# Scalar-engine activation-table preloading through a small scratch tile, at kernel start and around the last batch's statistics

A Trainium2 kernel in raw Bass, reviewed for correctness before it was run.

## The reference

~~~python
import numpy as np
import jax
import jax.numpy as jnp
def _softmax(x, axis=-1):
    return jax.nn.softmax(x, axis=axis)
def _gelu(x):
    return jax.nn.gelu(x, approximate=True)
def _silu(x):
    return jax.nn.silu(x)
def _sigmoid(x):
    return jax.nn.sigmoid(x)
def _layernorm(x, axis=-1, eps=1e-05):
    m = jnp.mean(x, axis=axis, keepdims=True)
    v = jnp.var(x, axis=axis, keepdims=True)
    return (x - m) / jnp.sqrt(v + eps)
def _scatter_add(tgt, idx, src, axis=0):
    return tgt.at[idx].add(src)
def _segment_sum(src, seg, n):
    return jax.ops.segment_sum(src, seg, n)
kernel_name = 'mk_lm_tower_d1_tok_ids4096_r4_5703ee'
def setup_inputs(seed: int=0):
    np.random.seed(seed)
    _w = jnp.asarray
    def _rec_inputs():
        import jax
        import jax.numpy as jnp
        _rk = jax.random.key(seed)
        x = jax.random.randint(jax.random.fold_in(_rk, 1), (4, 512), 0, 50399, jnp.int32)
        return x
    x = _rec_inputs()
    def _L0_tok_setup():
        import jax, jax.numpy as jnp
        import numpy as np
        SHARDS = 8
        VOCAB = 12600
        VS = VOCAB // SHARDS
        D = 1024
        SEQ = 512
        B = 4
        key = jax.random.key(seed)
        k1, k2, k3 = jax.random.split(key, 3)
        x = jax.random.randint(k1, (B, SEQ), 0, VOCAB, dtype=jnp.int32)
        kernel = jax.random.normal(k2, (SHARDS, VS, D), jnp.float32) * (1.0 / np.sqrt(VOCAB))
        bias = jnp.zeros((D,), jnp.float32)
        pos_emb = jax.random.normal(k3, (SEQ, D), jnp.float32) * 0.02
        return {'x': x, 'kernel': kernel, 'bias': bias, 'pos_emb': pos_emb}
    _L0_tok_all = _L0_tok_setup()
    _L0_tok_in = {k: v for k, v in _L0_tok_all.items() if k in ('kernel', 'bias', 'pos_emb')}
    del _L0_tok_all
    def _L0_attn_setup():
        import jax, jax.numpy as jnp
        import numpy as np
        B, S, EMB = (2, 512, 1024)
        NHEADS, KVHEADS, HEAD_D = (32, 8, 128)
        SPLITS = (NHEADS * HEAD_D, KVHEADS * HEAD_D, KVHEADS * HEAD_D)
        key = jax.random.key(seed)
        k1, k2, k3 = jax.random.split(key, 3)
        q = jax.random.normal(k1, (B, S, EMB), dtype=jnp.float32)
        w_qkv = jax.random.normal(k2, (sum(SPLITS), EMB), dtype=jnp.float32) * 0.02
        w_dense = jax.random.normal(k3, (EMB, NHEADS * HEAD_D), dtype=jnp.float32) * 0.02
        return {'q': q, 'w_qkv': w_qkv, 'w_dense': w_dense}
    _L0_attn_all = _L0_attn_setup()
    _L0_attn_in = {k: v for k, v in _L0_attn_all.items() if k in ('w_qkv', 'w_dense')}
    del _L0_attn_all
    def _L0_ffn_setup():
        import jax, jax.numpy as jnp
        import numpy as np
        B, L, H, Dh, M = (4, 512, 16, 64, 256)
        D = H * Dh
        key = jax.random.key(seed)
        kx, ku, kd, kp = jax.random.split(key, 4)
        x = jax.random.normal(kx, (B, L, D), dtype=jnp.float32)
        up = jax.random.normal(ku, (H, Dh, M), dtype=jnp.float32)
        down = jax.random.normal(kd, (H, M, Dh), dtype=jnp.float32)
        perm = jax.random.permutation(kp, D)
        return {'x': x, 'up': up, 'down': down, 'perm': perm}
    _L0_ffn_all = _L0_ffn_setup()
    _L0_ffn_in = {k: v for k, v in _L0_ffn_all.items() if k in ('up', 'down', 'perm')}
    del _L0_ffn_all
    return {'x': x, 'L0_tok_kernel': _L0_tok_in['kernel'], 'L0_tok_bias': _L0_tok_in['bias'], 'L0_tok_pos_emb': _L0_tok_in['pos_emb'], 'L0_attn_w_qkv': _L0_attn_in['w_qkv'], 'L0_attn_w_dense': _L0_attn_in['w_dense'], 'L0_ffn_up': _L0_ffn_in['up'], 'L0_ffn_down': _L0_ffn_in['down'], 'L0_ffn_perm': _L0_ffn_in['perm']}
def reference(x, L0_tok_kernel, L0_tok_bias, L0_tok_pos_emb, L0_attn_w_qkv, L0_attn_w_dense, L0_ffn_up, L0_ffn_down, L0_ffn_perm):
    import jax
    import jax.numpy as jnp
    def _L0_tok_ref(x, kernel, bias, pos_emb):
        import jax, jax.numpy as jnp
        import numpy as np
        SHARDS = 8
        VOCAB = 12600
        VS = VOCAB // SHARDS
        D = 1024
        SEQ = 512
        B = 4
        shards, vs, d = kernel.shape
        starts = jnp.arange(shards, dtype=x.dtype) * vs
        def step(acc, shard):
            start, W = shard
            idx = jnp.clip(x - start, 0, vs - 1)
            return (acc + W[idx], None)
        acc0 = jnp.zeros(x.shape + (d,), kernel.dtype)
        out, _ = jax.lax.scan(step, acc0, (starts, kernel))
        out = out + shards * bias + pos_emb
        return out
    def _L0_attn_ref(q, w_qkv, w_dense):
        import jax, jax.numpy as jnp
        import numpy as np
        B, S, EMB = (2, 512, 1024)
        NHEADS, KVHEADS, HEAD_D = (32, 8, 128)
        SPLITS = (NHEADS * HEAD_D, KVHEADS * HEAD_D, KVHEADS * HEAD_D)
        Bq, Sq, _ = q.shape
        qkv = q @ w_qkv.T
        qs, ks, vs = jnp.split(qkv, np.cumsum(SPLITS)[:-1], axis=-1)
        G = NHEADS // KVHEADS
        qh = qs.reshape(Bq, Sq, KVHEADS, G, HEAD_D)
        kh = ks.reshape(Bq, Sq, KVHEADS, HEAD_D)
        vh = vs.reshape(Bq, Sq, KVHEADS, HEAD_D)
        scale = 1.0 / jnp.sqrt(jnp.float32(HEAD_D))
        scores = jnp.einsum('bskgd,btkd->bkgst', qh, kh) * scale
        causal = jnp.tril(jnp.ones((Sq, Sq), dtype=bool))
        scores = jnp.where(causal, scores, jnp.finfo(scores.dtype).min)
        probs = jax.nn.softmax(scores, axis=-1)
        attn = jnp.einsum('bkgst,btkd->bskgd', probs, vh)
        attn = attn.reshape(Bq, Sq, NHEADS * HEAD_D)
        return attn @ w_dense.T
    def _L0_ffn_ref(x, up, down, perm):
        import jax, jax.numpy as jnp
        import numpy as np
        B, L, H, Dh, M = (4, 512, 16, 64, 256)
        D = H * Dh
        b, l, Dm = x.shape
        h, d = (up.shape[0], up.shape[1])
        unperm = jnp.argsort(perm)
        t = x.reshape(b * l, Dm)
        t = t[:, perm]
        t = t.reshape(b * l, h, d)
        t = jnp.einsum('bhd,hdm->bhm', t, up)
        t = jax.nn.gelu(t, approximate=False)
        t = jnp.einsum('bhm,hmd->bhd', t, down)
        t = t.reshape(b * l, h * d)
        t = t[:, unperm]
        out = t.reshape(b, l, Dm)
        return out
    h = _L0_tok_ref(x, L0_tok_kernel, L0_tok_bias, L0_tok_pos_emb)
    h = h + _L0_attn_ref(_layernorm(h, axis=-1), L0_attn_w_qkv, L0_attn_w_dense)
    h = h + _L0_ffn_ref(_layernorm(h, axis=-1), L0_ffn_up, L0_ffn_down, L0_ffn_perm)
    return h
_drawn_inputs = setup_inputs
def setup_inputs(seed=0):
    import zlib
    import numpy as np
    out = dict(_drawn_inputs(seed))
    spreads = {'L0_tok_bias': (0.0, 0.1)}
    factors = {'L0_tok_pos_emb': 3.367}
    for name, (base, spread) in spreads.items():
        noise = np.random.default_rng([zlib.crc32(name.encode()), seed]).standard_normal(out[name].shape)
        drawn = base * np.exp(spread * noise) if base else spread * noise
        out[name] = jnp.asarray(drawn.astype(out[name].dtype))
    for name, factor in factors.items():
        out[name] = (out[name] * factor).astype(out[name].dtype)
    return out
~~~

## The kernel before

This version passed the check below.

Parts that the change does not touch are left out, as marked.

~~~python
from collections import namedtuple
from contextlib import ExitStack
import concourse.bass as bass
from concourse import mybir
F32 = mybir.dt.float32
F32R = mybir.dt.float32r
BF16 = mybir.dt.bfloat16
I32 = mybir.dt.int32
U32 = mybir.dt.uint32
ALU = mybir.AluOpType
ACT = mybir.ActivationFunctionType
P = 128
B, S, E = 4, 512, 1024
G, HQ, D = 8, 4, 128
KT = E // P
TT = S // P
SHARDS, VS = 8, 1575
VOCAB = SHARDS * VS
HEADS, DH, MH = 16, 64, 256
PAIRS = HEADS // 2
EDGE = 2 * (SHARDS - 1) + SHARDS
SCALE = float(D) ** -0.5
EPS = 1e-5
LOWEST = -3.0e38
RAW, RW = 4, 11
P_OFF = [0, 128, 384, 768]
P_LEN = 1280
SC_AT = [(0, 0), (0, 256), (1, 0), (2, 0)]
PT_OFF = [0, 512, 896]
PT_LEN = 1152
Step = namedtuple("Step", "kind b g i")
FIRST = ("S0 N0 Q2 H0 Ta0 H1 Tb0 H2 S1 H3 E1 N1 Q3 H4 Ta1 PV0 Tb1 H5 S2 H6 E2 N2 H7 Q0 Ta2 PV1 Tb2 S3 K N3 Q1 Ta3 PV2 "
         "Tb3 V PV3 VT")
MID = ("S0 N0 Q2 D0 Ta0 D1 Tb0 S1 N1 Q3 D2 Ta1 D3 Tb1 S2 D4 D5 N2 D6 D7 PV0 Ta2 Q0 Tb2 S3 PV1 K N3 Q1 Ta3 "
       "PV2 Tb3 V PV3 VT")
STATS = ("S0 N0 Q2 D0 Ta0 D1 Tb0 S1 N1 Q3 D2 Ta1 D3 Tb1 S2 D4 D5 N2 D6 D7 Z0 PV0 Z1 Ta2 Z2 Q0 Tb2 Z3 S3 Z4 PV1 K N3 "
# ... lines 37 to 39 left out
MLP = ("S0 N0 Q2 q D0 Ta0 f D1 Tb0 S1 N1 Q3 D2 Ta1 D3 Tb1 S2 p F D4 D5 N2 D6 D7 u0 u1 PV0 u2 u3 Ta2 Q0 Tb2 S3 P N3 "
       "PV1 o K U0 U1 Ta3 PV2 U2 U3 Q1 Tb3 V PV3 VT")
GATHER = ("S0 N0 Q2 q A D0 Ta0 D1 Tb0 S1 N1 Q3 G0 D2 Ta1 D3 Tb1 S2 G1 D4 D5 N2 D6 G2 D7 PV0 Ta2 Q0 Tb2 S3 PV1 G3 K N3 Q1 "
          "Ta3 PV2 Tb3 V PV3 VT")
EMBED = ("S0 N0 Q2 D0 B0 Ta0 D1 B1 Tb0 S1 N1 Q3 D2 B2 Ta1 D3 B3 Tb1 S2 D4 D5 N2 D6 D7 B4 PV0 B5 Ta2 Q0 B6 Tb2 S3 B7 "
         "PV1 K N3 Q1 Ta3 PV2 Tb3 V PV3 VT")
TURN = ("S0 N0 Q2 D0 Ta0 La4 D1 Tb0 S1 N1 Lb4 Q3 Ta1 X0 D2 Tb1 X1 S2 X2 D3 D4 N2 D5 D6 D7 X3 PV0 X4 X5 Ta2 Tb2 S3 X6 "
        "X7 PV1 Q0 N3 K Q1 Ta3 PV2 Tb3 V PV3 VT")
LAST = ("S0 N0 Q2 D0 Ta0 D1 Tb0 S1 N1 Q3 W D2 Ta1 PV0 Tb1 S2 D3 D4 N2 D5 Ta2 PV1 Tb2 S3 D6 N3 D7 PV2 Ta3 d0 Tb3 d1 "
        "PV3")
START = ("A G0 G1 G2 G3 J0 B0 B1 J1 La0 B2 B3 Lb0 J2 La1 X0 X1 Lb1 B4 B5 J3 La2 X2 X3 Lb2 B6 B7 La3 X4 X5 Lb3 X6 X7 "
         "Q0 K Q1 V VT")
REST = "D0 D1 D2 D3 D4 Z0 Z1 D5 Z2 Z3 D6 D7 Z4 Z5 Z6 Z7 Y0 Y1"
def unit(order, b, g):
    n = 8 * b + g
    out = []
    for t in order.split():
# ... lines 57 to 59 left out
        if kind in ("S", "E", "N", "Ta", "Tb", "PV", "d") or t in ("Q2", "Q3"):
            out.append(Step(kind, b, g, i))
            if kind == "S" and f"E{i}" not in order.split():
                out.append(Step("E", b, g, i))
        elif kind in ("Q", "K", "V", "VT"):
# ... lines 65 to 79 left out
        elif kind == "q":
            if pair > 0 and b > 0:
                out.append(Step("O", b - 1, 0, pair - 1))
        elif kind == "u":
# ... lines 84 to 110 left out
STEPS = schedule()
JOBS = ("Q", "K", "V", "D", "H", "Z", "Y", "B", "X", "O", "end O")
class Tally:
    def __init__(self):
        jobs = [s for s in STEPS if s.kind in JOBS and s[:2] != ("B", 0)]
        self.at = {s: n for n, s in enumerate(STEPS)}
        self.job = {s: n for n, s in enumerate(jobs)}
# ... lines 118 to 124 left out
                own = [("dense", 8 * s.g + s.i)]
            else:
                own = []
            if own:
                self.tile[s] = len(self.tiles)
            self.tiles += own
            user += [s] * len(own)
        self.user, self.splits, place = user, {s: [] for s in STEPS}, 0
        for m in range(RW):
            first = Step("B", 0, 0, m) if m < 4 else Step("X", 0, 0, m - 3) if m < 10 else Step("Q", 0, 0, 0)
            self.splits[first].append(m)
        for m in range(RW, len(self.tiles)):
            place = max(place, self.at[user[m - RW]])
            self.splits[STEPS[place]].append(m)
        self.ups, self.scores, ups, scores = {}, {}, 0, 0
        for s in STEPS:
            self.ups[s], self.scores[s] = ups, scores
            ups += s.kind == "U"
            scores += s.kind == "S"
        self.la = {s: n for n, s in enumerate(s for s in STEPS if s.kind == "La")}
def tower_kernel(nc, x_cols, x_row, table, bias, pos, edge_cols, w_qkv, w_dense, w_mlp, perm_cols, out):
    scratch = nc.dram_tensor("h1_rows", [E, S], F32).ap()
    weights = {"qkv": w_qkv, "dense": w_dense}
    tally = Tally()
    job, splits, tiles = tally.job, tally.splits, tally.tiles
    NT = len(tiles)
    def bank(s):
        return job[s] % 2
    def full(s):
        return job[s] + 1
    def before(s):
        return job[s] // 2
    def head(s):
        return 4 * (8 * s.b + s.g) + s.i
    def turn_a(s):
        return 9 * (8 * s.b + s.g) + {"VT": 0, "Ta": 1 + 2 * s.i, "Tb": 2 + 2 * s.i}[s.kind]
    def turn_b(s):
        return 5 * (8 * s.b + s.g) + {"VT": 0, "Ta": 1 + s.i}[s.kind]
    ctx = ExitStack()
    with ctx:
        def sb(name, shape, dt, at=ctx):
            return at.enter_context(nc.sbuf_tensor(name, shape, dt))
        def ps(name, shape, dt=F32):
            return ctx.enter_context(nc.psum_tensor(name, shape, dt))
        def sem(name):
            return ctx.enter_context(nc.semaphore(name))
        with ExitStack() as own:
            xn_hi = sb("xn_hi", [P, KT, S], F32R, own)
            xn_lo = sb("xn_lo", [P, KT, S], F32R, own)
        end_w = sb("end_w", [P, 2 * PAIRS, S], F32)
        hacc = sb("hacc", [P, KT, S], F32)
        w_raw = sb("w_raw", [P, RAW, S], F32)
        with ExitStack() as own:
            w_hi = sb("w_hi", [P, RW, S], F32R, own)
            w_lo = sb("w_lo", [P, RW, S], F32R, own)
        end_y = sb("end_y", [P, RW, S], F32)
        end_g = sb("end_g", [P, RW, S], F32)
        q_hi = sb("q_hi", [P, 2, S], F32R)
        q_lo = sb("q_lo", [P, 2, S], F32R)
        k_hi = sb("k_hi", [P, S], F32R)
        k_lo = sb("k_lo", [P, S], F32R)
        v_hi = sb("v_hi", [P, TT - 1, D], F32R)
        v_lo = sb("v_lo", [P, TT - 1, D], F32R)
        with ExitStack() as own:
            at_hi = sb("at_hi", [P, HQ, S], F32R, own)
            at_lo = sb("at_lo", [P, HQ, S], F32R, own)
        first_pos = sb("first_pos", [P, TT, E], F32)
        pt_hi = sb("pt_hi", [P, 2, PT_LEN], F32R)
        pt_lo = sb("pt_lo", [P, 2, PT_LEN], F32R)
        q_first = sb("q_first", [P, 2, P], F32)
        k_first = sb("k_first", [P, P], F32)
        pt_last = sb("pt_last", [P, 2, P], F32)
        v_last = sb("v_last", [P, D], F32)
        prob = sb("prob", [P, P_LEN], F32)
        v_feat = prob[:, 0:S]
        mlp_w = sb("mlp_w", [P, 2, S], F32)
        y = sb("y", [P, 2, S], F32)
        mean2 = sb("mean2", [P, S], F32)
        rstd2 = sb("rstd2", [P, S], F32)
        hp = sb("hp", [P, 2, S], F32)
        mask = sb("mask", [P, S], F32)
        ident = sb("ident", [P, P], F32)
        ones = sb("ones", [P, P], F32)
        edges = sb("edges", [96, E], BF16)
        coef = sb("coef", [96, B * S], BF16)
        edge_consts = sb("edge_consts", [96, 2], F32)
        xi = sb("xi", [P, B * TT], I32)
        rows = sb("rows", [P, B * TT], I32)
        perm = sb("perm", [P, KT], I32)
        perm_out = sb("perm_out", [P, B, KT], I32)
        stats = sb("stats", [P, TT, 2, 6], F32)
        moments = sb("moments", [P, TT, 2], F32)
        var_eps = sb("var_eps", [P, TT], F32)
        inv_var = sb("inv_var", [P, TT], F32)
        rstd = sb("rstd", [P, TT], F32)
        shift = sb("shift", [P, TT], F32)
        stats2 = sb("stats2", [P, TT, 2, 6], F32)
        moments2 = sb("moments2", [P, TT, 2], F32)
        var_eps2 = sb("var_eps2", [P, TT], F32)
        inv_var2 = sb("inv_var2", [P, TT], F32)
        root2 = sb("root2", [P, TT], F32)
        row_max = sb("row_max", [P, TT], F32)
        neg_max = sb("neg_max", [P, TT], F32)
        row_sum = sb("row_sum", [P, TT], F32)
        inv_sum = sb("inv_sum", [P, TT], F32)
        with ExitStack() as own:
            h_tok = sb("h_tok", [P, TT, E], F32, own)
            row_buf = sb("row_buf", [P, E], F32, own)
        with ExitStack() as own:
            g = sb("g", [P, 4, S], F32, own)
        with ExitStack() as own:
            end_at_hi = sb("end_at_hi", [P, HQ, S], F32R, own)
            end_at_lo = sb("end_at_lo", [P, HQ, S], F32R, own)
        end_rows = h_tok[:, :, :].rearrange("p c (h n) -> p (c h) n", h=2)
        sc = ps("sc", [P, 3, S])
        tp = ps("tp", [P, 2, S])
        pv = ps("pv", [P, S])
        fb = ps("fb", [P, 2, S])
        const_in = sem("const_in")
        xi_in = sem("xi_in")
        x_row_in = sem("x_row_in")
        edge_in = sem("edge_in")
        edge_step = sem("edge_step")
        rows_ready = sem("rows_ready")
        zeroed = sem("zeroed")
        selected = sem("selected")
        coef_rest = sem("coef_rest")
        pos_in = [sem(f"pos_in{c}") for c in range(TT)]
        gathered = [sem(f"gathered{c}") for c in range(TT)]
        h_placed = sem("h_placed")
        first_full = sem("first_full")
        first_free = sem("first_free")
        h_stats = sem("h_stats")
        h_moments = sem("h_moments")
        var_step = sem("var_step")
        shift_done = sem("shift_done")
        rstd_done = sem("rstd_done")
        row_ready = sem("row_ready")
        job_full = sem("job_full")
        bank_free = [sem("bank0_free"), sem("bank1_free")]
        split_hi = sem("split_hi")
        w_in = [sem(f"w_in{k}") for k in range(RAW)]
        w_rounded = sem("w_rounded")
        w_ready = sem("w_ready")
        x_hi = sem("x_hi")
        tpa_full = sem("tpa_full")
        tpb_full = sem("tpb_full")
        tpa_hi = sem("tpa_hi")
        tpb_hi = sem("tpb_hi")
        tpa_free = sem("tpa_free")
        tpb_free = sem("tpb_free")
        sc_full = sem("sc_full")
        tile_max = sem("tile_max")
        max_ready = sem("max_ready")
        exp_done = sem("exp_done")
        inv_ready = sem("inv_ready")
        prob_ready = sem("prob_ready")
        pv_full = sem("pv_full")
        at_rounded = sem("at_rounded")
        pv_free = sem("pv_free")
        stored = sem("stored")
        stat_step = sem("stat_step")
        root_done = sem("root_done")
        mean_diag = sem("mean_diag")
        root_diag = sem("root_diag")
        turned = [sem("turned0"), sem("turned1")]
        centred = sem("centred")
        scaled = sem("scaled")
        mlp_in = [sem("mlp_in0"), sem("mlp_in1")]
        up_full = sem("up_full")
        g_done = sem("g_done")
        scattered = [sem("scattered0"), sem("scattered1")]
        apart = sem("apart")
        end_weights = sem("end_weights")
        end_turned = [sem(f"end_turned{p}") for p in range(PAIRS)]
        end_centred = sem("end_centred")
        end_scaled = sem("end_scaled")
        end_up_full = sem("end_up_full")
        end_g_done = sem("end_g_done")
        def up_bank(s):
            if s.kind == "U":
                return sc[:, (4 * PAIRS * s.b + s.i) % 3, :]
            return (sc[:, 0, :], sc[:, 1, :], sc[:, 2, :], tp[:, 0, :], tp[:, 1, :], pv[:, :])[s.i % 6]
        def first_bank(i):
            return (sc[:, 0, :], sc[:, 1, :], sc[:, 2, :], tp[:, 0, :], tp[:, 1, :], pv[:, :])[i % 6]
        def heads_of(s):
            return (end_at_hi, end_at_lo) if (s.b, s.g) == (B - 1, G - 1) else (at_hi, at_lo)
        def normal(b, c):
            return prob[:, 0:E] if b == 0 and c % 2 else row_buf[:, :]
        def free(s):
            return bank_free[bank(s)], job[s] // 2 + 1
        block = ctx.enter_context(nc.Block())
        @block.sync
        def _(sp):
            def load(m):
                name, index = tiles[m]
                sp.dma_start(w_raw[:, m % RAW, :], weights[name][index]).then_inc(w_in[m % RAW], 16)
            def positions(place):
                for c in range(TT):
                    sp.dma_start(place[:, c, :], pos[c * P:(c + 1) * P, :]).then_inc(pos_in[c], 16)
            def token_row(at, t0, t1, done):
                sp.dma_start(hacc[at, 0:4, :].rearrange("p a n -> p (a n)")[:, t0:t1].bitcast(I32),
                             x_row[:, t0:t1].partition_broadcast(32)).then_inc(done, 16)
            sp.dma_start(xi[:, :], x_cols).then_inc(xi_in, 16)
            for part in range(3):
                at = slice(32 * part, 32 * part + 32)
                sp.dma_start(edge_consts[at, :], edge_cols).then_inc(const_in, 16)
                token_row(at, 0, S, const_in)
            sp.wait_ge(edge_in, 144)
            positions(first_pos)
            for m in range(RAW):
# ... lines 336 to 339 left out
            for s in STEPS:
                if s.kind == "A" and s.b > 0:
                    sp.wait_ge(job_full, full(Step("O", s.b - 2, 0, PAIRS - 1) if s.b > 1 else Step("H", 0, 0, 7)))
                    positions(h_tok)
                if s.kind == "D" and s.g == G - 1:
                    if s.i == 0 and s.b > 0:
                        sp.wait_ge(turned[0], 64 * s.b)
                        sp.wait_ge(turned[1], 64 * s.b)
# ... lines 348 to 363 left out
        def _(pe):
# ... lines 365 to 418 left out
            def down(s, ready, before, weight, act_of):
# ... lines 420 to 426 left out
                mm.then_inc(job_full, 1)
            pe.wait_ge(zeroed, 4)
            pe.wait_ge(selected, 2)
            for s in STEPS:
# ... lines 431 to 442 left out
                elif s.kind == "Tb":
                    pe.wait_ge(tpa_free, turn_a(s))
                    turn(0, 0, 2, 2)
                    turn(0, P, 3, 2).then_inc(tpa_full, 1)
                elif s.kind == "PV":
                    values(s)
                elif s.kind == "VT":
                    pe.wait_ge(*free(Step("V", s.b, s.g, 0)))
                    if turn_a(s) > 0:
                        pe.wait_ge(tpa_free, turn_a(s))
                        pe.wait_ge(tpb_free, turn_b(s))
                    for j in range(TT):
                        mm = pe.transpose(tp[:, j // 2, (j % 2) * P:(j % 2 + 1) * P],
                                          v_feat[:, j * P:(j + 1) * P], ident[:, :])
                        if j == 1:
                            mm.then_inc(tpa_full, 1)
                    mm.then_inc(tpb_full, 1)
                elif s.kind in ("Q", "K", "V"):
                    if s.kind == "Q" and s.g == 0 and s.i == 0:
                        pe.wait_ge(*free(Step("X", s.b, 0, 7)))
                    dst = start_job(s)
                    for half in range(2):
                        m = tally.tile[s] + half
                        pe.wait_ge(w_ready, m + 1)
                        for k in range(4):
                            w = slice(k * P, (k + 1) * P)
                            mm = product(dst, w_hi[:, m % RW, w], w_lo[:, m % RW, w], xn_hi[:, 4 * half + k, :],
                                         xn_lo[:, 4 * half + k, :], half + k == 0, half == 1 and k == 3)
                    mm.then_inc(job_full, 1)
                elif s.kind == "d":
                    dense(Step("D", *s[1:]), 0, HQ - 1)
                elif s.kind == "D":
                    begun = Step("d", *s[1:]) in tally.at
                    dense(s, HQ - 1 if begun else 0, HQ).then_inc(job_full, 1)
                elif s.kind == "H":
                    half, c = s.i // 4, s.i % 4
                    if s.i == 0 and s.b > 0:
                        pe.wait_ge(*free(Step("B", s.b, 0, 7)))
                    elif s.i == 0:
                        pe.wait_ge(first_free, 8)
                    four(start_job(s), lambda j: h_tok[:, c, (4 * half + j) * P:(4 * half + j + 1) * P])
                elif s.kind == "Z":
                    half, c = s.i // 4, s.i % 4
                    if c == 0:
                        pe.wait_ge(*free(Step("D", s.b, G - 1, 4 * half + 3)))
                    four(start_job(s), lambda j: hacc[:, 4 * half + j, c * P:(c + 1) * P])
                elif s.kind == "Y":
                    pe.wait_ge(root_diag if s.i else mean_diag, s.b + 1)
                    dst = start_job(s)
                    pe.matmul(dst, ones[:, :], hp[:, 0, :] if s.i else y[:, 0, :], start=True, stop=True)\
                        .then_inc(job_full, 1)
                elif s.kind == "B":
                    c, half = s.i // 2, s.i % 2
                    if s.b == 0 and s.i == 0:
                        pe.wait_ge(edge_step, 7)
                    if s.b == 1 and s.i == 0:
                        pe.wait_ge(coef_rest, 1)
                    if s.b == 0 and s.i > 5:
                        pe.wait_ge(first_free, s.i - 5)
                    dst = start_job(s) if s.b > 0 else first_bank(s.i)
                    mm = pe.matmul(dst, coef[:, s.b * S + c * P:s.b * S + (c + 1) * P],
                                   edges[:, half * S:(half + 1) * S], start=True, stop=s.b > 0)
                    if s.b == 0:
                        pe.wait_ge(h_placed, c + 1)
                        mm = pe.matmul(dst, ident[:, :], h_tok[:, c, half * S:(half + 1) * S], start=False, stop=True)
                    mm.then_inc(job_full if s.b > 0 else first_full, 1)
                elif s.kind == "X":
                    c, half = s.i // 2, s.i % 2
                    if half == 0:
                        pe.wait_ge(row_ready, 4 * s.b + (c + 1))
                    four(start_job(s), lambda j: normal(s.b, c)[:, (4 * half + j) * P:(4 * half + j + 1) * P])
                elif s.kind == "U":
                    n, w = PAIRS * s.b + s.i // 4, s.i % 4
                    if w == 0:
                        pe.wait_ge(mlp_in[n % 2], 16 * (n // 2 + 1))
                        pe.wait_ge(scaled, n + 1)
                        pe.wait_ge(exp_done, 4 * tally.scores[s])
                    if tally.ups[s] > 2:
                        pe.wait_ge(g_done, tally.ups[s] - 2)
                    up(up_bank(s), w, mlp_w[:, n % 2, :], y[:, n % 2, :], up_full)
                elif s.kind == "end U":
                    p, w = s.i // 4, s.i % 4
                    if s.i == 0:
                        pe.wait_ge(end_weights, 16 * PAIRS)
                    if w == 0:
                        pe.wait_ge(end_scaled, p + 1)
                    if s.i > 5:
                        pe.wait_ge(end_g_done, s.i - 5)
                    up(up_bank(s), w, end_w[:, p, :], end_y[:, p, :], end_up_full)
                elif s.kind == "O":
                    n = PAIRS * s.b + s.i
                    down(s, g_done, 4 * n, mlp_w[:, n % 2, :], lambda w: g[:, w, :])
                elif s.kind == "end O":
                    down(s, end_g_done, 4 * s.i, end_w[:, s.i, :], lambda w: end_g[:, (4 * s.i + w) % PAIRS, :])
        @block.scalar
        def _(act):
            copy = ACT.Copy
            act.wait_ge(zeroed, 1)
            shards = table.rearrange("(s v) e -> s v e", v=VS)
            n = SHARDS - 1
            for part in range(3):
                at = 32 * part
                act.dma_start(row_buf[at:at + n, :], shards[0:n, VS - 1, :]).then_inc(edge_in, 16)
                act.dma_start(row_buf[at + n:at + 2 * n, :], shards[1:SHARDS, 0, :]).then_inc(edge_in, 16)
                act.dma_start(row_buf[at + 2 * n:at + EDGE, :], bias.partition_broadcast(SHARDS)).then_inc(edge_in, 16)
            def split(m):
                act.wait_ge(w_in[m % RAW], 16 * (m // RAW + 1))
                act.activation(w_hi[:, m % RW, :], w_raw[:, m % RAW, :], copy).then_inc(w_rounded, 1)
            def normalise_tokens(b, c):
                if b > 0 and c > 0:
                    act.wait_ge(job_full, full(Step("X", b, 0, 2 * c - 1)))
                elif c > 1:
                    act.wait_ge(job_full, full(Step("X", b, 0, 2 * c - 3)))
                act.activation(normal(b, c), h_tok[:, c, :], ACT.Identity,
                               scale=rstd[:, c:c + 1], bias=shift[:, c:c + 1]).then_inc(row_ready, 1)
            for s in STEPS:
                if s.kind == "E":
                    act.wait_ge(max_ready, head(s) + 1)
                    for t in range(TT):
                        at, c = SC_AT[t]
                        w = P * (t + 1)
                        act.activation(prob[:, P_OFF[t]:P_OFF[t] + w], sc[:, at, c:c + w], ACT.Exp,
                                       bias=neg_max[:, t:t + 1], scale=SCALE,
                                       accum_out=row_sum[:, t:t + 1]).then_inc(exp_done, 1)
                elif s.kind == "Ta":
                    r = s.i % 2
                    act.wait_ge(tpa_full, turn_a(s) + 1)
                    act.activation(pt_hi[:, r, 0:S], tp[:, 0, :], copy).then_inc(tpa_hi, 1)
                    act.wait_ge(tpb_full, turn_b(s) + 1)
                    act.activation(pt_hi[:, r, S:S + 384], tp[:, 1, 0:384], copy)
                    act.activation(pt_last[:, r, :], tp[:, 1, 384:S], copy).then_inc(tpb_hi, 1)
                elif s.kind == "Tb":
                    act.wait_ge(tpa_full, turn_a(s) + 1)
                    act.activation(pt_hi[:, s.i % 2, 896:PT_LEN], tp[:, 0, 0:256], copy).then_inc(tpa_hi, 1)
                elif s.kind == "PV":
                    act.wait_ge(pv_full, head(s) + 1)
                    act.activation(heads_of(s)[0][:, s.i, :], pv[:, :], copy).then_inc(at_rounded, 1)
                elif s.kind in ("Q", "K"):
                    act.wait_ge(job_full, full(s))
                    if s.kind == "K":
                        act.activation(k_first[:, :], fb[:, bank(s), 0:P], copy)
                        act.activation(k_hi[:, :], fb[:, bank(s), :], copy).then_inc(split_hi, 1)
                    else:
                        act.activation(q_first[:, s.i % 2, :], fb[:, bank(s), 0:P], copy)
                        act.activation(q_hi[:, s.i % 2, P:S], fb[:, bank(s), P:S], copy).then_inc(split_hi, 1)
                elif s.kind == "V":
                    act.wait_ge(job_full, full(s))
                    act.activation(v_feat, fb[:, bank(s), :], copy).then_inc(bank_free[bank(s)], 1)
                elif s.kind == "VT":
                    act.wait_ge(tpa_full, turn_a(s) + 1)
                    act.activation(v_hi[:, 0:2, :], tp[:, 0, 0:256].rearrange("p (j d) -> p j d", j=2), copy)\
                       .then_inc(tpa_hi, 1)
                    act.wait_ge(tpb_full, turn_b(s) + 1)
                    act.activation(v_hi[:, 2, :], tp[:, 1, 0:D], copy)
                    act.activation(v_last[:, :], tp[:, 1, D:2 * D], copy).then_inc(tpb_hi, 1)
                elif s.kind == "H":
                    half, c = s.i // 4, s.i % 4
                    if s.i == 0 and s.b > 0:
                        act.wait_ge(stored, 128 * s.b)
                    act.wait_ge(job_full, full(s))
                    act.activation(hacc[:, 4 * half:4 * half + 4, c * P:(c + 1) * P],
                                   fb[:, bank(s), :].rearrange("p (j t) -> p j t", j=4), copy)\
                       .then_inc(bank_free[bank(s)], 1)
                elif s.kind == "Y":
                    act.wait_ge(job_full, full(s))
                    act.activation((rstd2 if s.i else mean2)[:, :], fb[:, bank(s), :], copy)\
                       .then_inc(bank_free[bank(s)], 1)
                elif s.kind == "Z" and s.i == 7:
                    act.wait_ge(stat_step, 6 * s.b + 6)
                    act.activation(root2[:, :], inv_var2[:, :], ACT.Sqrt).then_inc(root_done, 1)
                elif s.kind == "B" and s.b == 0:
                    c, half = s.i // 2, s.i % 2
                    act.wait_ge(h_stats, s.i + 1)
                    act.activation(h_tok[:, c, half * S:(half + 1) * S], first_bank(s.i), copy)\
                       .then_inc(first_free, 1)
                elif s.kind == "La":
                    cs = slice(s.i, s.i + 1) if s.i < TT else slice(0, TT)
                    act.wait_ge(var_step, 2 * tally.la[s] + 2)
                    act.activation(rstd[:, cs], inv_var[:, cs], ACT.Sqrt).then_inc(rstd_done, 1)
                elif s.kind == "Lb":
                    act.wait_ge(shift_done, tally.la[Step("La", *s[1:])] + 1)
                    if s.b == 0:
                        act.wait_ge(first_free, 2 * s.i + 2)
                    normalise_tokens(s.b, s.i % TT)
                elif s.kind == "X":
                    c, half = s.i // 2, s.i % 2
                    act.wait_ge(job_full, full(s))
                    act.activation(xn_hi[:, 4 * half:4 * half + 4, c * P:(c + 1) * P],
                                   fb[:, bank(s), :].rearrange("p (j t) -> p j t", j=4), copy).then_inc(x_hi, 1)
                    if s.b > 0 and half == 1 and c + 1 < TT:
                        normalise_tokens(s.b, c + 1)
                elif s.kind == "U":
                    n, w = PAIRS * s.b + s.i // 4, s.i % 4
                    if n > 0 and w == 0:
                        act.wait_ge(job_full, full(Step("O", (n - 1) // PAIRS, 0, (n - 1) % PAIRS)))
                    act.wait_ge(up_full, 4 * n + w + 1)
                    act.activation(g[:, w, :], up_bank(s), ACT.Gelu).then_inc(g_done, 1)
                elif s.kind == "end U":
                    p, w = s.i // 4, s.i % 4
                    if p > 1 and w == 0:
                        act.wait_ge(job_full, full(Step("end O", s.b, 0, p - 2)))
                    act.wait_ge(end_up_full, s.i + 1)
                    act.activation(end_g[:, s.i % PAIRS, :], up_bank(s), ACT.Gelu).then_inc(end_g_done, 1)
                for m in splits[s]:
                    if m >= RW:
                        act.wait_ge(job_full, full(tally.user[m - RW]))
                    split(m)
        @block.vector
        def _(dve):
            dve.memset(row_buf[:, :], 0.0).then_inc(zeroed, 1)
            for t, value in ((mask[:, :], 0.0), (ident[:, :], 0.0), (ones[:, :], 1.0)):
                dve.memset(t, value).then_inc(zeroed, 1)
            dve.wait_ge(xi_in, 16)
            dve.tensor_scalar(rows[:, :], xi[:, :], 0, VOCAB - 1, ALU.max, ALU.min).then_inc(rows_ready, 1)
            def coefficients(t0, t1):
                return dve.tensor_scalar(coef[:, t0:t1],
                                         hacc[0:96, 0:4, :].rearrange("p a n -> p (a n)")[:, t0:t1].bitcast(I32),
                                         edge_consts[:, 0:1], edge_consts[:, 1:2], ALU.mult, ALU.is_ge)
            steps = [0]
            def step(ins):
                ins.then_inc(edge_step, 1)
                steps[0] += 1
                dve.wait_ge(edge_step, steps[0])
            dve.wait_ge(const_in, 96)
            step(coefficients(0, S))
            dve.wait_ge(edge_in, 144)
            step(dve.tensor_copy(edges[:, :], row_buf[0:96, :]))
            step(dve.tensor_tensor(row_buf[0:96, :], row_buf[0:96, :], edges[:, :], ALU.subtract))
            step(dve.tensor_copy(edges[32:64, :], row_buf[32:64, :]))
            step(dve.tensor_copy(edges[64:96, :], row_buf[64:96, :]))
            step(dve.tensor_tensor(row_buf[64:96, :], row_buf[64:96, :], edges[64:96, :], ALU.subtract))
            step(dve.tensor_copy(edges[64:96, :], row_buf[64:96, :]))
            dve.wait_ge(selected, 2)
            for s in STEPS:
                if s.kind == "S":
                    n = head(s)
                    for t in range(TT):
                        at, c = SC_AT[t]
                        w = P * (t + 1)
                        if t != 1:
                            dve.wait_ge(sc_full, 3 * n + max(t, 1))
                            dve.sem_inc(apart, 1)
                        one = sc[:, at, c:c + w]
                        dve.tensor_tensor_reduce(one, one, mask[:, S - w:S], 1.0, LOWEST, ALU.add, ALU.max,
                                                 row_max[:, t:t + 1]).then_inc(tile_max, 1)
                    dve.wait_ge(tile_max, 4 * n + 4)
                    dve.tensor_scalar(neg_max[:, :], row_max[:, :], -SCALE, None, ALU.mult).then_inc(max_ready, 1)
                elif s.kind == "N":
                    n = head(s)
                    dve.wait_ge(exp_done, 4 * n + 4)
                    dve.reciprocal(inv_sum[:, :], row_sum[:, :]).then_inc(inv_ready, 1)
                    dve.wait_ge(inv_ready, n + 1)
                    for t in range(TT):
                        at = prob[:, P_OFF[t]:P_OFF[t] + P * (t + 1)]
                        dve.tensor_scalar(at, at, inv_sum[:, t:t + 1], None, ALU.mult).then_inc(prob_ready, 1)
                elif s.kind == "Ta":
                    r = s.i % 2
                    dve.wait_ge(tpa_hi, turn_a(s) + 1)
                    dve.tensor_tensor(pt_lo[:, r, 0:S], tp[:, 0, :], pt_hi[:, r, 0:S], ALU.subtract)\
                       .then_inc(tpa_free, 1)
                    dve.wait_ge(tpb_hi, turn_b(s) + 1)
                    dve.tensor_tensor(pt_lo[:, r, S:896], tp[:, 1, 0:384], pt_hi[:, r, S:896], ALU.subtract)\
                       .then_inc(tpb_free, 1)
                elif s.kind == "Tb":
                    r = s.i % 2
                    dve.wait_ge(tpa_hi, turn_a(s) + 1)
                    dve.tensor_tensor(pt_lo[:, r, 896:PT_LEN], tp[:, 0, 0:256], pt_hi[:, r, 896:PT_LEN],
                                      ALU.subtract).then_inc(tpa_free, 1)
                elif s.kind == "PV":
                    dve.wait_ge(at_rounded, head(s) + 1)
                    hi, lo = heads_of(s)
                    dve.tensor_tensor(lo[:, s.i, :], pv[:, :], hi[:, s.i, :], ALU.subtract).then_inc(pv_free, 1)
                elif s.kind in ("Q", "K"):
                    r, at = s.i % 2, slice(0 if s.kind == "K" else P, S)
                    hi, lo = (k_hi[:, at], k_lo[:, at]) if s.kind == "K" else (q_hi[:, r, at], q_lo[:, r, at])
                    dve.wait_ge(split_hi, tally.qk[s] + 1)
# ... lines 719 to 731 left out
                elif s.kind == "D":
                    if s.g == 0 and s.i % 4 == 0:
                        dve.wait_ge(*free(Step("H", s.b, 0, s.i + 3)))
                    dve.wait_ge(job_full, full(s))
# ... lines 736 to 761 left out
                elif s.kind == "B":
                    c, half = s.i // 2, s.i % 2
                    at = h_tok[:, c, half * S:(half + 1) * S]
                    if s.b > 0 and half == 0:
                        dve.wait_ge(gathered[c], 16 * s.b + 16)
                    if s.b > 0:
# ... lines 768 to 830 left out
        def _(pool):
            pool.wait_ge(zeroed, 3)
            pool.affine_select(out=mask[:, S - P:S], in_=mask[:, S - P:S], compare_op=ALU.is_ge, fill=LOWEST,
                               base=0, pattern=[[-1, P]], channel_multiplier=1).then_inc(selected, 1)
# ... lines 835 to 887 left out
def kernel(x, L0_tok_kernel, L0_tok_bias, L0_tok_pos_emb, L0_attn_w_qkv, L0_attn_w_dense,
# ... lines 889 to 922 left out
    args = [nc.dram_tensor(f"in_{name}", a.shape, mybir.dt.from_np(a.dtype), kind="ExternalInput").ap()
            for name, a in arrays.items()]
    out = nc.dram_tensor("out_rows", [B * E, S], F32, kind="ExternalOutput").ap()
# ... lines 926 to 930 left out
~~~

## The change

The change issues dummy one-column activations so that the Sqrt and Gelu tables are loaded while the scalar engine would otherwise be waiting. One Sqrt runs during start-up before the first `rstd`. Another runs at `Z0` of the last batch, before `root2` is needed. A Gelu follows `root2`, so the closing MLP finds its table already in place. The results go to a new scratch tile `warm` that nothing reads.

~~~diff
--- before.py
+++ after.py
@@ -226,8 +226,9 @@
         row_max = sb("row_max", [P, TT], F32)
         neg_max = sb("neg_max", [P, TT], F32)
         row_sum = sb("row_sum", [P, TT], F32)
         inv_sum = sb("inv_sum", [P, TT], F32)
+        warm = sb("warm", [P, 1], F32)
         with ExitStack() as own:
             h_tok = sb("h_tok", [P, TT, E], F32, own)
             row_buf = sb("row_buf", [P, E], F32, own)
         with ExitStack() as own:
@@ -544,8 +545,10 @@
                 at = 32 * part
                 act.dma_start(row_buf[at:at + n, :], shards[0:n, VS - 1, :]).then_inc(edge_in, 16)
                 act.dma_start(row_buf[at + n:at + 2 * n, :], shards[1:SHARDS, 0, :]).then_inc(edge_in, 16)
                 act.dma_start(row_buf[at + 2 * n:at + EDGE, :], bias.partition_broadcast(SHARDS)).then_inc(edge_in, 16)
+            act.wait_ge(zeroed, 4)
+            act.activation(warm[:, :], ones[:, 0:1], ACT.Sqrt)
             def split(m):
                 act.wait_ge(w_in[m % RAW], 16 * (m // RAW + 1))
                 act.activation(w_hi[:, m % RW, :], w_raw[:, m % RAW, :], copy).then_inc(w_rounded, 1)
             def normalise_tokens(b, c):
@@ -606,11 +609,15 @@
                 elif s.kind == "Y":
                     act.wait_ge(job_full, full(s))
                     act.activation((rstd2 if s.i else mean2)[:, :], fb[:, bank(s), :], copy)\
                        .then_inc(bank_free[bank(s)], 1)
+                elif s.kind == "Z" and s.i == 0 and s.b == B - 1:
+                    act.activation(warm[:, :], ones[:, 0:1], ACT.Sqrt)
                 elif s.kind == "Z" and s.i == 7:
                     act.wait_ge(stat_step, 6 * s.b + 6)
                     act.activation(root2[:, :], inv_var2[:, :], ACT.Sqrt).then_inc(root_done, 1)
+                    if s.b == B - 1:
+                        act.activation(warm[:, :], ones[:, 0:1], ACT.Gelu)
                 elif s.kind == "B" and s.b == 0:
                     c, half = s.i // 2, s.i % 2
                     act.wait_ge(h_stats, s.i + 1)
                     act.activation(h_tok[:, c, half * S:(half + 1) * S], first_bank(s.i), copy)\
~~~

## The check

The check is the build for the chip, then a run in the instruction-level simulator with its race detector on. The run must end, and the outputs must be finite and agree with the reference within bounds. The ways it can end:

A. it passes
B. a data race: two accesses to the same memory (SBUF, PSUM or DRAM) that nothing orders, a PSUM bank conflict among them
C. a semaphore race: a wait that different increments can meet, or an increment or clear that is not ordered with a wait and can change what the wait sees
D. deadlock or hang: instructions wait on each other for ever, whether the build finds the cycle, the simulator stops, or the run times out
E. NaN or inf turns up in an output or on the way
F. wrong values: finite, but they differ from the reference by more than the check allows
G. a read of memory that was never written or still holds another tile's data, or an access out of bounds
H. the build refuses the kernel: no space, an operand or instruction that the hardware rules do not allow, or a check of the builder such as low-precision accumulation
I. the chip stops the program with an error

## The review, before the run

**Ordering of `warm` (least trusted).** Only ACT touches `warm`: three writes, no reads, and no `then_inc` on any of them.

- Start-up write to the `Z0` write of b=3: the two are hundreds of ACT instructions apart. The existing code already relies on a later ACT increment covering an earlier ACT instruction. In `Ta`, the `pt_hi[:, r, S:S + 384]` copy has no increment, and `tpb_hi` on the `pt_last` copy covers it for DVE. By the same rule `w_rounded` covers the first `warm` write. The chain returns to ACT through GpSimd, PE and `job_full`, so this pair is ordered.
- `Z0` write to the Gelu write after `Z7`: `REST` is `D0 D1 D2 D3 D4 Z0 Z1 D5 Z2 Z3 D6 D7 Z4 Z5 Z6 Z7 Y0 Y1`.
  - ACT's branches shown do nothing for `D`, or for `Z1` to `Z6`.
  - The weight splits run `RW` = 11 tiles ahead. The final split sits at the user of tile NT-12, which falls before `REST`, because `REST` uses only eight dense tiles.
  - The ACT stream is therefore `warm` Sqrt, wait `stat_step` 24, `root2` Sqrt with `root_done`, `warm` Gelu.
  - `stat_step` comes from the statistics side and acknowledges no ACT instruction after the `Z0` write. No semaphore closes this pair; only ACT program order does.
- The Trainium skill's "PSUM — Partial Sum Buffer" page calls the ScalarE queue strict FIFO. Both writes cover the same 4 bytes per partition through the same pipe, so the later one lands later. The hazard documented for one engine is read-after-write, and the kernel guards it with `tile_max`, `inv_ready` and `step`. Nothing reads `warm`, so that hazard cannot arise. The remaining risk is a detector that demands a semaphore even for same-engine write after write.

**Reads of `ones`.** DVE's memsets increment `zeroed` for `row_buf`, `mask`, `ident` and `ones`, four in all with `ones` last. The new `act.wait_ge(zeroed, 4)` therefore covers `ones` exactly. No later write to `ones` appears, and PE only reads it in `Y`. The two later reads inherit the wait.

**Deadlock.** The four memsets depend on nothing. ACT issues its nine edge DMAs before the new wait, so `edge_in` still reaches 144. The `Z0` branch adds no wait, and the Gelu follows `root_done` without delaying its increment.

**Branch order.** `Z` with i=0 had no ACT branch before, and the i=7 branch still matches. `for m in splits[s]` stays outside the chain. b = 3 appears in `REST`, so each dummy is emitted once.

**Semaphore counts.** No increment was added, so every `root_done`, `stat_step`, `g_done` and `job_full` target is unchanged.

**Space.** Counting live tiles per partition, with each `own` group counted once through its replacement:

- `end_w` 32768, `hacc` 16384, `w_raw` 8192, `end_y` plus `end_g` 45056
- q, k and v pairs 15360, `first_pos` 16384, `pt` pair 18432
- the middle tiles from `q_first` to `coef` 33792
- small tiles about 920, `h_tok` plus `row_buf` 20480

The total is about 207.8 KB against about 212,800 bytes; the Trainium skill's SBUF page gives about 208 KiB usable. Four more bytes, or 32 if padded, fit.

**Aliasing and alignment.** `warm` precedes the `h_tok`/`row_buf` group. `g` and `end_at_hi`/`end_at_lo` start at the same shifted base, so the overlay is unchanged. Every tile after it has 4-byte elements, so even an unpadded 4-byte shift is legal.

**Operands.** `rstd[:, cs]` already runs Sqrt on a `[P, 1]` slice with default bias, and Gelu is already used. The inputs are 1.0, so Sqrt and Gelu give finite values.

**Numerics.** No value on the data path changes. Any table switch is placed by the compiler, so a dummy activation cannot leave the wrong set active for a later one.

Chances: A 0.65, B 0.27, C 0.01, D 0.01, E 0.01, F 0.01, G 0.01, H 0.02, I 0.01.

Forecast: A

## The result

The version failed with a data race.

~~~text
RaceCondition: Single-core race (core 0)
WRITE(warm) without proper synchronization with prior op WRITE(warm) which is Activation instruction #2451, but this WRITE is only synchronized with Activation instructions through #2450.
Prior Instruction I-21892 : ACT Activation out=[dt.float32@warm_set:[[1, 128], [1, 1]]] in=[dt.float32@ones_set:[[128, 128], [1, 1]], 0, 1, 0] func=ActivationFunctionType.Sqrt 
Current Instruction I-21895 : ACT Activation out=[dt.float32@warm_set:[[1, 128], [1, 1]]] in=[dt.float32@ones_set:[[128, 128], [1, 1]], 0, 1, 0] func=ActivationFunctionType.Gelu 
~~~

## The repair

A later version passed the same check. Against the failing version:

~~~diff
--- before.py
+++ after.py
@@ -221,19 +221,19 @@
         stats2 = sb("stats2", [P, TT, 2, 6], F32)
         moments2 = sb("moments2", [P, TT, 2], F32)
         var_eps2 = sb("var_eps2", [P, TT], F32)
         inv_var2 = sb("inv_var2", [P, TT], F32)
         root2 = sb("root2", [P, TT], F32)
         row_max = sb("row_max", [P, TT], F32)
         neg_max = sb("neg_max", [P, TT], F32)
         row_sum = sb("row_sum", [P, TT], F32)
         inv_sum = sb("inv_sum", [P, TT], F32)
-        warm = sb("warm", [P, 1], F32)
+        warm = sb("warm", [P, 3], F32)
         with ExitStack() as own:
             h_tok = sb("h_tok", [P, TT, E], F32, own)
             row_buf = sb("row_buf", [P, E], F32, own)
         with ExitStack() as own:
             g = sb("g", [P, 4, S], F32, own)
         with ExitStack() as own:
             end_at_hi = sb("end_at_hi", [P, HQ, S], F32R, own)
             end_at_lo = sb("end_at_lo", [P, HQ, S], F32R, own)
         end_rows = h_tok[:, :, :].rearrange("p c (h n) -> p (c h) n", h=2)
@@ -541,19 +541,19 @@
             act.wait_ge(zeroed, 1)
             shards = table.rearrange("(s v) e -> s v e", v=VS)
             n = SHARDS - 1
             for part in range(3):
                 at = 32 * part
                 act.dma_start(row_buf[at:at + n, :], shards[0:n, VS - 1, :]).then_inc(edge_in, 16)
                 act.dma_start(row_buf[at + n:at + 2 * n, :], shards[1:SHARDS, 0, :]).then_inc(edge_in, 16)
                 act.dma_start(row_buf[at + 2 * n:at + EDGE, :], bias.partition_broadcast(SHARDS)).then_inc(edge_in, 16)
             act.wait_ge(zeroed, 4)
-            act.activation(warm[:, :], ones[:, 0:1], ACT.Sqrt)
+            act.activation(warm[:, 0:1], ones[:, 0:1], ACT.Sqrt)
             def split(m):
                 act.wait_ge(w_in[m % RAW], 16 * (m // RAW + 1))
                 act.activation(w_hi[:, m % RW, :], w_raw[:, m % RAW, :], copy).then_inc(w_rounded, 1)
             def normalise_tokens(b, c):
                 if b > 0 and c > 0:
                     act.wait_ge(job_full, full(Step("X", b, 0, 2 * c - 1)))
                 elif c > 1:
                     act.wait_ge(job_full, full(Step("X", b, 0, 2 * c - 3)))
                 act.activation(normal(b, c), h_tok[:, c, :], ACT.Identity,
@@ -605,24 +605,24 @@
                     act.wait_ge(job_full, full(s))
                     act.activation(hacc[:, 4 * half:4 * half + 4, c * P:(c + 1) * P],
                                    fb[:, bank(s), :].rearrange("p (j t) -> p j t", j=4), copy)\
                        .then_inc(bank_free[bank(s)], 1)
                 elif s.kind == "Y":
                     act.wait_ge(job_full, full(s))
                     act.activation((rstd2 if s.i else mean2)[:, :], fb[:, bank(s), :], copy)\
                        .then_inc(bank_free[bank(s)], 1)
                 elif s.kind == "Z" and s.i == 0 and s.b == B - 1:
-                    act.activation(warm[:, :], ones[:, 0:1], ACT.Sqrt)
+                    act.activation(warm[:, 1:2], ones[:, 0:1], ACT.Sqrt)
                 elif s.kind == "Z" and s.i == 7:
                     act.wait_ge(stat_step, 6 * s.b + 6)
                     act.activation(root2[:, :], inv_var2[:, :], ACT.Sqrt).then_inc(root_done, 1)
                     if s.b == B - 1:
-                        act.activation(warm[:, :], ones[:, 0:1], ACT.Gelu)
+                        act.activation(warm[:, 2:3], ones[:, 0:1], ACT.Gelu)
                 elif s.kind == "B" and s.b == 0:
                     c, half = s.i // 2, s.i % 2
                     act.wait_ge(h_stats, s.i + 1)
                     act.activation(h_tok[:, c, half * S:(half + 1) * S], first_bank(s.i), copy)\
                        .then_inc(first_free, 1)
                 elif s.kind == "La":
                     cs = slice(s.i, s.i + 1) if s.i < TT else slice(0, TT)
                     act.wait_ge(var_step, 2 * tally.la[s] + 2)
                     act.activation(rstd[:, cs], inv_var[:, cs], ACT.Sqrt).then_inc(rstd_done, 1)
~~~

## Which parts matter

Each of these was run through the same check:

- only the part of the repair at lines 230 to 230 (from `warm = sb("warm", [P, 1], F32)`) of the failing version: was refused by the build ("AssertionError: activation free size mismatch: AP[0] has 3 elements per partition, AP[1] has 1 elements per partition /   line 933, in kernel: tower_kernel(nc, *args, out) /   line 538, in tower_kernel: @block.scalar")
- only the part of the repair at lines 614 to 614 (from `act.activation(warm[:, :], ones[:, 0:1], ACT.Sqrt)`) of the failing version: was refused by the build ("IndexError: slice (Some(1), Some(2), None) for dimension 1 is out of range [0, 1] for [128, 1] /   line 933, in kernel: tower_kernel(nc, *args, out) /   line 538, in tower_kernel: @block.scalar")
- only the part of the repair at lines 619 to 619 (from `act.activation(warm[:, :], ones[:, 0:1], ACT.Gelu)`) of the failing version: was refused by the build ("IndexError: slice (Some(2), Some(3), None) for dimension 1 is out of range [0, 1] for [128, 1] /   line 933, in kernel: tower_kernel(nc, *args, out) /   line 538, in tower_kernel: @block.scalar")
- the repair without its part at lines 230 to 230 (from `warm = sb("warm", [P, 1], F32)`) of the failing version: was refused by the build ("IndexError: slice (Some(1), Some(2), None) for dimension 1 is out of range [0, 1] for [128, 1] /   line 933, in kernel: tower_kernel(nc, *args, out) /   line 538, in tower_kernel: @block.scalar")
- the repair without its part at lines 550 to 550 (from `act.activation(warm[:, :], ones[:, 0:1], ACT.Sqrt)`) of the failing version: was refused by the build ("AssertionError: activation free size mismatch: AP[0] has 3 elements per partition, AP[1] has 1 elements per partition /   line 933, in kernel: tower_kernel(nc, *args, out) /   line 538, in tower_kernel: @block.scalar")
- the repair without its part at lines 614 to 614 (from `act.activation(warm[:, :], ones[:, 0:1], ACT.Sqrt)`) of the failing version: was refused by the build ("AssertionError: activation free size mismatch: AP[0] has 3 elements per partition, AP[1] has 1 elements per partition /   line 933, in kernel: tower_kernel(nc, *args, out) /   line 538, in tower_kernel: @block.scalar")

## Why

**The two writes.** Both are on the scalar engine, both cover the whole of `warm` (`[P, 1]`), and neither has a `then_inc`. The message gives the earlier as `func=ActivationFunctionType.Sqrt` and the later as `func=ActivationFunctionType.Gelu`, each with out `[[1, 128], [1, 1]]`. The only Gelu into `warm` is the one after `root2`, under `if s.b == B - 1`. Two Sqrts write `warm`, one at start-up and one at `Z0` of the last batch. Activation number 2451 and the close identifiers I-21892 and I-21895 fit the `Z0` one.

**Order of events for b = 3.** `REST` is `D0 D1 D2 D3 D4 Z0 Z1 D5 Z2 Z3 D6 D7 Z4 Z5 Z6 Z7 Y0 Y1`. The scalar stream between the two writes is:

1. At `Z0`, `act.activation(warm[:, :], ones[:, 0:1], ACT.Sqrt)`, with no wait of its own and no increment.
2. At `Z7`, `act.wait_ge(stat_step, 6 * s.b + 6)`, that is 24.
3. `root2` Sqrt, which increments `root_done`.
4. `act.activation(warm[:, :], ones[:, 0:1], ACT.Gelu)`.

The message says the Gelu is ordered after Activation instructions "through #2450", one short of the Sqrt at #2451. A semaphore chain that comes back to ACT can cover only ACT instructions at or before the last one whose increment fed the chain. The `Z0` Sqrt feeds nothing. `root2` does increment `root_done`, but ACT does not wait on anything derived from it before the Gelu. The `stat_step` wait can therefore vouch for earlier ACT work and not for #2451. Program order on one engine did not count as order for this pair of overlapping writes. The message does not name #2450.

The start-up Sqrt and the `Z0` Sqrt overlap as well. The message is not about them, and a long chain of increments lies between the two.

**The repair.** `warm` becomes `[P, 3]`, and the three dummies write columns 0:1, 1:2 and 2:3. The reported pair now writes columns 1 and 2, so no byte is shared and no order is needed. This removes the conflict and does not hide it. No wait or increment was added, so the two activations remain as unordered as before.

What matters is that line 614 (`Z0` Sqrt) and line 619 (Gelu) differ in column. Line 230 supplies the columns. Line 550 (start-up Sqrt) has to change only because `warm[:, :]` on a three-column tile no longer matches `ones[:, 0:1]`. Nothing shown requires a column of its own for start-up.

**What the runs of parts settle.** All six were refused by the build, with `IndexError` where a column is missing or `activation free size mismatch` where a dummy still writes three. They show only that the shapes of the pieces must agree. None reached the race detector, so they do not rank the separations. Line 550 alone would be legal, since `warm[:, 0:1]` is the whole of the old tile, and should leave the race; not run. Two columns, with the Gelu alone in the second, should be enough; not run. An increment on the `Z0` Sqrt with an ACT wait before the Gelu should also order the pair; not run.

## On a chip

Probably no harm: no line reads `warm`, so whichever write lands last, no output depends on it (this rests on the code). The Trainium skill's PSUM page calls the ScalarE queue strict FIFO, but no page measures the order in which two overlapping ScalarE writes land without a semaphore between them, so how they land on silicon is not shown.

## The review in hindsight

The review found the exact pair and wrote the cause down: "No semaphore closes this pair; only ACT program order does." It then chose A with B at 0.27.

What went wrong is the weight put on "Both writes cover the same 4 bytes per partition through the same pipe, so the later one lands later." As a claim about the chip, the result does not contradict it. The review did name the remaining risk, "a detector that demands a semaphore even for same-engine write after write", but rated it too low. The sentence "The hazard documented for one engine is read-after-write" says nothing of how the detector treats write-after-write, and the review cited no overlapping same-engine pair in the passing version that lacked a wait.

Its own rule pointed to the race. It accepted the start-up pair because a later ACT increment returned to ACT through other engines. The same rule applied to `Z0` and Gelu gives no covering increment, which it said. The check includes a race detector, so the argument that nothing reads `warm` did not settle the outcome.

The rest of the forecast's groundwork on `zeroed`, `ones`, space and branch order was not contradicted by the result.

## What to carry to other kernels

When dummy instructions share a scratch tile, treat it as a real buffer: here the race detector rejected two scalar-engine writes to the same bytes with no semaphore chain between them, even though nothing reads the result. For each such pair, find the last increment on a compute instruction or an explicit drain of that engine that returns to it before the second write, and see whether it lies at or after the first write. If the values are thrown away, give each dummy its own column, and change the tile's width and every full-tile slice together, since the build refused the partial edits that were run.
